# A change to a kernel

A Trainium2 kernel in raw Bass. Each change is traced through the code before it is run; then its result is given, and at the end why.

## The inputs

From the reference program:

~~~python
kernel_name = 'mk_decoder_postln_d2_seqx_r4_19e76b'
~~~

The reference program's inputs, by name, type and shape:

~~~text
x: float32 [4, 512, 512]
fside_BxS2xS2_0: float32 [4, 512, 512]
ctx_1024: float32 [4, 512, 256]
L0_attn_in_proj_w: float32 [2048, 512]
L0_attn_conv_w: float32 [1024, 4]
L0_attn_conv_b: float32 [1024]
L0_attn_x_proj_w: float32 [160, 1024]
L0_attn_dt_proj_w: float32 [1024, 128]
L0_attn_dt_proj_b: float32 [1024]
L0_attn_A_log: float32 [1024, 16]
L0_attn_D: float32 [1024]
L0_attn_out_proj_w: float32 [512, 1024]
L0_ffn_w_gate: float32 [2048, 512]
L0_ffn_w_up: float32 [2048, 512]
L0_ffn_w_down: float32 [512, 2048]
L1_attn_mu_x: float32 [512]
L1_attn_Wx1: float32 [512, 160]
L1_attn_Wx2: float32 [5, 32, 512]
L1_attn_Wr: float32 [512, 256]
L1_attn_Ww1: float32 [512, 64]
L1_attn_Ww2: float32 [64, 256]
L1_attn_bw: float32 [256]
L1_attn_Wk: float32 [512, 256]
L1_attn_Wv: float32 [512, 512]
L1_attn_Wg: float32 [512, 512]
L1_attn_bonus: float32 [32, 8]
L1_attn_gn_w: float32 [16]
L1_attn_gn_b: float32 [16]
L1_attn_Wo: float32 [512, 512]
L1_xattn_in_proj_w: float32 [512, 256]
L1_xattn_conv_w: float32 [512, 1, 4]
L1_xattn_conv_b: float32 [512]
L1_xattn_x_proj_w: float32 [48, 512]
L1_xattn_dt_proj_w: float32 [512, 16]
L1_xattn_dt_proj_b: float32 [512]
L1_xattn_A_log: float32 [512, 16]
L1_xattn_D: float32 [512]
L1_ffn_Wr: float32 [512, 8]
L1_ffn_Wg: float32 [8, 512, 352]
L1_ffn_Wu: float32 [8, 512, 352]
L1_ffn_Wd: float32 [8, 352, 512]
L1_ffn_Sg: float32 [512, 1408]
L1_ffn_Su: float32 [512, 1408]
L1_ffn_Sd: float32 [1408, 512]
L1_ffn_Wsg: float32 [512, 1]
~~~

## The kernel

This version passes the check below. Parts that the changes do not touch are left out, as marked.

~~~python
from contextlib import ExitStack, contextmanager
import concourse.bass as bass
from concourse import mybir
F32 = mybir.dt.float32
BF16 = mybir.dt.bfloat16
ALU = mybir.AluOpType
ACT = mybir.ActivationFunctionType
AX = mybir.AxisListType
P = 128
T = 512
KM = 4
B = 4
NST = 16
GRP = 4
SLOT = 1536
RING = 4
EPS_LN = 1e-5
EPS_Q = 1e-6
QMAX = 127.0
ROUND = 12582912.0
J0, KI0, TR0 = 8, 4, 128
J1, KI1, TR1 = 4, 2, 16
FFN_TILES = 16
# ... lines 24 to 32 stand in the diff
W_MOE = W_PREP0 + 8
NSLOTS = W_MOE + MOE_TILES
PARAMS = {}
_at = 0
for _name, _n in (("cw0", 4 * J0), ("cb0", J0), ("dtb0", J0), ("d0", J0), ("alog0", NST * J0),
                  ("cw1", 4 * J1), ("cb1", J1), ("dtb1", J1), ("d1", J1), ("alog1", NST * J1),
# ... lines 39 to 56 left out
class WeightStream:
    def __init__(self, source, ring, landed, used, first, skip=None):
        self.source, self.ring, self.landed, self.used = source, ring, landed, used
        self.first = first
# ... lines 61 to 70 left out
    def load_until(self, sp, slot, ahead, last):
        while self.issued < min(self.number(slot) + ahead, self.number(last)):
            n = self.issued
            if n >= RING:
                sp.wait_ge(self.used, n - RING + 1)
            source = self.first + n
            if self.skip and source >= self.skip[0]:
                source += self.skip[1] - self.skip[0]
            sp.dma_start(self.ring[:, n % RING, :, :], self.source[source]).then_inc(self.landed[n % RING], 16)
            self.issued += 1
    def wait(self, pe, slot):
        n = self.number(slot)
        pe.wait_ge(self.landed[n % RING], 16 * (n // RING + 1))
        return self.ring[:, n % RING, :, :]
    def done(self, slots=1):
        self.owed += slots
    def tell(self, product):
# ... lines 88 to 93 left out
        self.source, self.split, self.whole, self.parts, self.slots = source, split, whole, parts, slots
    def begin(self, sems):
        self.landed, self.stored = sems[0:RING], sems[RING:2 * RING]
# ... lines 97 to 126 left out
def high(x):
    flat = x.bitcast(BF16)
    if len(x.shape) == 3:
        return flat.rearrange("p k (t two) -> p k t two", two=2)[:, :, :, 1]
    return flat.rearrange("p (t two) -> p t two", two=2)[:, :, 1]
def low(engine, out, x):
    return engine.tensor_tensor(out, x, high(x), ALU.subtract)
def halves(region):
    return region.bitcast(BF16)
def product(k, pe, out, w, at, m, x_hi, x_lo, start, stop, rows=P, tell=False):
    rows = rows if isinstance(rows, slice) else slice(0, rows)
    w_hi, w_lo = w[rows, 0, at:at + m], w[rows, 1, at:at + m]
    mm = pe.matmul(out, w_hi, x_hi, start=start, stop=False)
    if tell:
        k.w.tell(mm)
    pe.matmul(out, w_hi, x_lo, start=False, stop=False)
# ... lines 143 to 279 stand in the diff
            pool.tensor_copy(rest_hi, rest[0]).then_inc(parted, 1)
            n = 1
            for rows, depth in ((slice(32, 64), 1), (slice(64, 96), 2)):
                for i in range(depth):
                    pool.wait_ge(parted, n)
                    pool.tensor_tensor(rest[1 - i][rows, :], rest[i][rows, :], rest_hi[rows, :], ALU.subtract).then_inc(parted, 1)
                    pool.wait_ge(parted, n + 1)
                    pool.tensor_copy(rest_hi[rows, :], rest[1 - i][rows, :]).then_inc(parted, 1)
# ... lines 288 to 338 stand in the diff
        y, dt, dtx, aneg = (k.y0, k.dt0, k.dtx0, k.a0) if which == 0 else (k.y1, k.dt1, k.dtx1, k.a1)
    groups = 0 if J is None else (NST // GRP) * J
    with ExitStack() as ctx:
        def sem(name):
            return k.sem(f"{tag}_{name}")
        if splitter:
            splitter.begin([sem(n) for n in splitter.SEMAPHORES])
# ... lines 346 to 348 left out
        gate_mm, up_mm, th, silu, hid, weighted, down = [sem(n) for n in ("gate_mm", "up_mm", "th", "silu", "hid", "weighted", "down")]
        hidlo, xsplit = sem("hidlo"), sem("xsplit")
        bc_mm, bc_in, decay, inp, scanned, read, half, summed = [
            sem(n) for n in ("bc_mm", "bc_in", "decay", "inp", "scanned", "read", "half", "summed")]
        blk = ctx.enter_context(nc.Block())
        t2, h2 = k.hid_t, k.hid_h
        bc = k.bc[:, :].rearrange("p (b s n t) -> p b s n t", b=2, s=2, n=GRP)
        xlo, hlo = (k.moe_xlo, k.moe_hlo) if gated else (k.ffn_xlo, k.ffn_hlo)
        def gate_slot(jt):
# ... lines 358 to 362 left out
        def _(sp):
            stream_block(k, sp, slot + tiles, last)
            if splitter:
                splitter.move(sp)
        @blk.tensor
        def _(pe):
            def broadcast(i):
                ng, r = divmod(i, 2 * GRP)
                row = (r // GRP) * NST + ng * GRP + r % GRP
# ... lines 372 to 375 left out
            def gate(jt):
                wt = k.w.wait(pe, slot + jt)
                if jt >= 2:
                    pe.wait_ge(silu, jt - 1)
                for c in range(KM):
                    mm = product(k, pe, gate_slot(jt), wt, c * P, P, high(k.xr[:, c, :]), xlo[:, c, :], c == 0, c == KM - 1)
                mm.then_inc(gate_mm, 1)
            def up(jt):
                wt = k.w.wait(pe, slot + jt)
                if jt >= 1:
                    pe.wait_ge(hid, jt)
                for c in range(KM):
                    mm = product(k, pe, up_bank, wt, (KM + c) * P, P, high(k.xr[:, c, :]), xlo[:, c, :], c == 0, c == KM - 1,
                                 tell=(c == 0))
                mm.then_inc(up_mm, 1)
            def down_proj(jt):
                wt = k.w.wait(pe, slot + jt)
# ... lines 393 to 419 left out
        def _(act):
# ... lines 421 to 434 left out
            rows = [] if J is None else list(range(2 * NST))
# ... lines 436 to 515 left out
        def _(pool):
            def inputs(s):
# ... lines 518 to 522 left out
                pool.tensor_tensor(h4, bc[:, ng % 2, 0, :, :], dtx[:, j, None, :].broadcast_to([P, GRP, T]), ALU.mult).then_inc(inp, 1)
            def add_output(s):
                for i in range(2):
                    pool.wait_ge(half, s + 1)
                    if s or i:
                        pool.wait_ge(summed, 2 * s + i)
                    pool.tensor_tensor(y[:, s % J, :], y[:, s % J, :], k.hh[s % 2][:, i * T:(i + 1) * T], ALU.add).then_inc(summed, 1)
            if groups:
                inputs(0)
            for step in range(max(tiles, groups)):
                if step + 1 < groups:
                    inputs(step + 1)
                for n in split_now(step):
                    if splitter.by_pool(n):
# ... lines 537 to 552 stand in the diff
                sp.wait_ge(stored, 16)
        @blk.tensor
        def _(pe):
            for c in range(KM):
                pe.wait_ge(res, c + 1)
                mm = pe.matmul(k.ps[:, 4, :] if not k.parts_high else k.ps[:, 0, :], k.meanmat[:], k.xc[:, c, :],
                               start=(c == 0), stop=(c == KM - 1))
                if c == 0:
                    k.w.tell(mm)
            mm.then_inc(mean, 1)
            for c in range(KM):
                pe.wait_ge(sq, c + 1)
                mm = pe.matmul(k.ps[:, 5, :] if not k.parts_high else k.ps[:, 1, :], k.meanmat[:], k.xr[:, c, :],
                               start=(c == 0), stop=(c == KM - 1))
            mm.then_inc(var, 1)
# ... lines 568 to 570 left out
        def _(act):
            for c in range(KM):
                act.wait_ge(cent, c + 1)
                act.activation(k.xr[:, c, :], k.xc[:, c, :], ACT.Square).then_inc(sq, 1)
            act.wait_ge(sq, KM)
            act.activation(k.warm, k.eps, ACT.Ln).then_inc(warm, 1)
            act.wait_ge(var, 1)
            act.activation(k.row[:], var_bank, ACT.Ln, bias=k.eps[:, 0:1]).then_inc(ln, 1)
            act.wait_ge(ln, 1)
            act.activation(k.row[:], k.row[:], ACT.Exp, scale=-0.5).then_inc(rs, 1)
        @blk.vector
        def _(dve):
            for c in range(KM):
                dve.tensor_tensor(k.xc[:, c, :], parts[c], k.xr[:, c, :], ALU.add).then_inc(res, 1)
            dve.wait_ge(mean, 1)
            for c in range(KM):
                dve.tensor_tensor(k.xc[:, c, :], k.xc[:, c, :], mean_bank, ALU.subtract).then_inc(cent, 1)
# ... lines 588 to 630 stand in the diff
        n = kt * P
        xs = R[:, 0:2048].rearrange("p (k t) -> p k t", t=T)[:, 0:kt, :]
        ws = R[:, 2048:4096].rearrange("p (k t) -> p k t", t=T)[:, 0:kt, :]
        q1 = R[:, 4096:8192].rearrange("p (c f) -> p c f", c=8)[:, :, 0:n]
        qb = R[:, 8192:10240].bitcast(BF16).rearrange("p (c f) -> p c f", c=8)[:, :, 0:n]
        qT = R[:, 10240:12288].bitcast(BF16).rearrange("p (s k t) -> p s k t", s=2, t=T)
        sm = R[:, 12288:12416]
        H = R[:, 12800:14848].rearrange("p (c t) -> p c t", t=T)
        A = k.xc[:, :, :]
        psb = k.ps[:, :, :].bitcast(BF16)
        def col(i, m=None):
# ... lines 642 to 650 stand in the diff
            step = [0]
            def chain(ins):
                step[0] += 1
# ... lines 654 to 661 stand in the diff
            chain(dve.tensor_scalar(col(1), col(1), EPS_Q, None, ALU.max))
            chain(dve.reciprocal(col(2), col(1)))
            dve.tensor_tensor(col(3), col(0), col(2), ALU.mult).then_inc(amax, 1)
            dve.wait_ge(sact, 2)
            chain(dve.tensor_scalar(col(4), col(3), EPS_Q, None, ALU.max))
            chain(dve.reciprocal(col(5), col(4)))
            for c in range(kt):
                dve.tensor_scalar(xs[:, c, :], xt[:, c, :], col(5)[:, c:c + 1], None, ALU.mult).then_inc(smooth, 1)
            for c in range(kt):
                dve.tensor_scalar(ws[:, c, :], wt[:, c, :], col(4)[:, c:c + 1], None, ALU.mult).then_inc(smooth, 1)
            for c in range(8):
                dve.wait_ge(turned, c + 1)
                dve.tensor_reduce(col(6, 8)[:, c:c + 1], k.ps[:, c, 0:n], AX.X, ALU.max, apply_absolute_value=True).then_inc(rmax, 1)
            dve.wait_ge(rmax, 8)
            chain(dve.tensor_scalar(col(7, 8), col(6, 8), EPS_Q, 1.0 / QMAX, ALU.max, ALU.mult))
            sc_ins = dve.reciprocal(col(8, 8), col(7, 8))
            sc_ins.then_inc(sc, 1)
            dve.wait_ge(sc, 1)
# ... lines 680 to 686 left out
            for oc in range(4):
                dve.wait_ge(mm_done, oc + 1)
                dst = H[:, oc, :] if hidden else A[:, oc, :]
# ... lines 690 to 738 left out
def mix_inputs(nc, k, slot, last):
    with ExitStack() as ctx:
        dl, mixed, msplit, zmm, zdone, zsplit = [k.sem(f"mixin_{n}") for n in ("delta", "mixed", "msplit", "zmm", "zdone", "zsplit")]
        blk = ctx.enter_context(nc.Block())
        @blk.sync
        def _(sp):
            stream_block(k, sp, slot + 1, last)
# ... lines 746 to 760 left out
        def _(pe):
            wt = k.w.wait(pe, slot)
# ... lines 763 to 771 left out
        def _(act):
            for i, rows in ((0, P), (1, 32)):
                act.wait_ge(zmm, i + 1)
                act.activation(k.z[0:rows, i, :], k.ps[0:rows, i, :], ACT.Tanh).then_inc(zdone, 1)
def mix_projections(nc, k, slot, last):
    with ExitStack() as ctx:
        mus, mult, added, msplit, outp, taken, lowr, lsplit, gth, gdone = [
            k.sem(f"mixp_{n}") for n in ("mus", "mult", "added", "msplit", "outp", "taken", "lowr", "lsplit", "gth", "gdone")]
        blk = ctx.enter_context(nc.Block())
        FIRST = {0: 0, 1: 2, 2: 5, 3: 7, 4: 11}
        @blk.sync
        def _(sp):
            stream_block(k, sp, slot + 7, last)
        @blk.tensor
        def _(pe):
# ... lines 787 to 791 left out
            def mixes(i):
                wt = k.w.wait(pe, slots[i])
                q = 32 * (i % 4)
                for f in range(KM):
                    if i >= 1:
                        pe.wait_ge(mult, (i - 1) * KM + f + 1)
                    product(k, pe, k.ps[:, f, :], wt, f * P, P, high(k.zrow(i)), k.zrow_lo(i), True, True,
                            rows=slice(q, q + 32)).then_inc(mus, 1)
# ... lines 800 to 851 left out
        def _(pool):
            for i in range(5):
                for f in range(KM):
                    pool.wait_ge(mult, i * KM + f + 1)
                    pool.tensor_tensor(k.mx[i % 2][:, f, :], k.mx[i % 2][:, f, :], k.xr[:, f, :], ALU.add).then_inc(added, 1)
# ... lines 857 to 877 left out
        blk = ctx.enter_context(nc.Block())
# ... lines 879 to 881 left out
        def _(sp):
            stream_block(k, sp, slots_end, last)
        @blk.scalar
        def _(act):
            for q in range(2):
                for i in range(4):
                    a = act.activation(k.da[q][:, i, 1:T], k.ew[:, q, 1:T], ACT.Exp, scale=-1.0)
                a.then_inc(decay, 1)
# ... lines 890 to 949 left out
def mix_output(nc, k, slot, last):
    with ExitStack() as ctx:
        bon, bv, osum, mean, cent, sq, var, ln, rs, nrm, aff, gat, gsplit = [
            k.sem(f"mixo_{n}") for n in ("bon", "bv", "osum", "mean", "cent", "sq", "var", "ln", "rs", "nrm", "aff", "gat", "gsplit")]
        warm = k.sem("mixo_warm")
        blk = ctx.enter_context(nc.Block())
        o = k.oo
        @blk.sync
        def _(sp):
            stream_block(k, sp, slot + 2, last)
        @blk.tensor
        def _(pe):
# ... lines 962 to 972 left out
            for c in range(KM):
                if c % 2 == 0:
                    wt = k.w.wait(pe, slot + c // 2)
# ... lines 976 to 1016 left out
def finish_mixer1(nc, k, slots_end, last):
    with ExitStack() as ctx:
        turned, th, zg, yz = [k.sem(f"x1_{n}") for n in ("turned", "th", "zg", "yz")]
        blk = ctx.enter_context(nc.Block())
        @blk.sync
        def _(sp):
            stream_block(k, sp, slots_end, last)
        @blk.tensor
        def _(pe):
            for c in range(4):
                for f in range(KM):
                    mm = pe.transpose(k.ps[:, c, f * P:(f + 1) * P], k.xr[:, f, c * P:(c + 1) * P], k.ident[:])
                mm.then_inc(turned, 1)
        @blk.scalar
        def _(act):
            for c in range(4):
                act.wait_ge(turned, c + 1)
                act.activation(k.xc[:, c, :], k.ps[:, c, :], ACT.Tanh, scale=0.5).then_inc(th, 1)
        @blk.vector
        def _(dve):
            for c in range(4):
                dve.wait_ge(th, c + 1)
                dve.scalar_tensor_tensor(out=k.xc[:, c, :], in0=k.xc[:, c, :], scalar=1.0, in1=k.ps[:, c, :],
                                         op0=ALU.add, op1=ALU.mult).then_inc(zg, 1)
                dve.wait_ge(zg, c + 1)
                dve.scalar_tensor_tensor(out=k.y1[:, c, :], in0=k.xc[:, c, :], scalar=0.5, in1=k.y1[:, c, :],
                                         op0=ALU.mult, op1=ALU.mult).then_inc(yz, 1)
def route(nc, k, slots_end, last):
    with ExitStack() as ctx:
        logits, st, ex, exd, sg, sgd, gates, gmm, gcopy = [
            k.sem(f"route_{n}") for n in ("logits", "st", "ex", "exd", "sg", "sgd", "gates", "gmm", "gcopy")]
        blk = ctx.enter_context(nc.Block())
        S = k.xc[:, 0, :]
# ... lines 1050 to 1052 left out
        def _(sp):
            stream_block(k, sp, slots_end, last)
# ... lines 1055 to 1072 left out
        def _(dve):
# ... lines 1074 to 1091 left out
            for i in range(2):
# ... lines 1093 to 1097 left out
                if i == 0:
                    chain(dve.scalar_tensor_tensor(out=buf(4), in0=buf(6), scalar=-2.0, in1=buf(4), op0=ALU.mult, op1=ALU.add))
            chain(dve.tensor_tensor(buf(6), buf(6), buf(7), ALU.add))
            chain(dve.tensor_tensor(buf(9, 9)[:, :, 0:NEXP], buf(6), buf(3), ALU.mult))
            dve.wait_ge(sgd, 1)
            dve.tensor_scalar(buf(9, 9)[:, :, NEXP:NEXP + 1], buf(8, 1), 1.0, 0.5, ALU.add, ALU.mult).then_inc(gates, 1)
        @blk.scalar
        def _(act):
            lg = k.ps[:, 0, 0:64].rearrange("p (c e) -> p c e", c=4)
            act.wait_ge(ex, 1)
            act.activation(buf(8, 1), lg[:, :, NEXP:NEXP + 1], ACT.Tanh, scale=0.5).then_inc(sgd, 1)
            act.activation(buf(0), buf(0), ACT.Exp).then_inc(exd, 1)
# ... lines 1110 to 1123 stand in the diff
            pool.memset(k.da[1][:, :, 0:1], 0.0).then_inc(ready, 1)
            pool.memset(k.eps[:], EPS_LN).then_inc(ready, 1)
        @blk.scalar
        def _(act):
            act.wait_ge(p_in, 32)
            act.activation(k.a0, k.a0, ACT.Exp)
            act.activation(k.a1, k.a1, ACT.Exp).then_inc(rate, 1)
        @blk.vector
        def _(dve):
            dve.wait_ge(p_in, 32)
# ... lines 1134 to 1138 left out
            dve.tensor_copy(k.identb, k.ident).then_inc(neg, 1)
            dve.wait_ge(rate, 1)
            dve.tensor_scalar(k.a0, k.a0, -1.0, None, ALU.mult)
            dve.tensor_scalar(k.a1, k.a1, -1.0, None, ALU.mult).then_inc(neg, 1)
# ... lines 1143 to 1145 left out
        blk = ctx.enter_context(nc.Block())
        @blk.sync
        def _(sp):
            splitter.move(sp)
        @blk.scalar
        def _(act):
            for n in range(len(splitter.slots)):
                splitter.high_part(act, n)
        @blk.vector
        def _(dve):
            for n in range(len(splitter.slots)):
                if not splitter.by_pool(n):
                    splitter.low_part(dve, n)
        @blk.gpsimd
        def _(pool):
            for n in range(len(splitter.slots)):
                if splitter.by_pool(n):
                    splitter.low_part(pool, n)
def decoder(nc, xT, guwT, ctxT, wstream, params, squares, out):
    with ExitStack() as ctx:
# ... lines 1166 to 1173 left out
        k.y0, k.gs0, k.dt0, k.dtx0 = [tiles(r0, i * 4096, 8) for i in range(4)]
# ... lines 1175 to 1178 left out
        k.y1, k.dt1, k.dtx1 = [tiles(r1, i * 2048, 4) for i in range(3)]
# ... lines 1180 to 1185 left out
        k.z_lo = halves(r1[:, 3072:3584]).rearrange("p (i t) -> p i t", t=T)
        k.zrow = lambda i: k.z[32 * (i % 4):32 * (i % 4) + 32, i // 4, :]
        k.zrow_lo = lambda i: k.z_lo[32 * (i % 4):32 * (i % 4) + 32, i // 4, :]
        k.lowrank_lo = halves(r0[0:64, 13312:13568])
        k.xr, k.xc = [sb(n, [P, KM, T]) for n in ("xr", "xc")]
        k.ctxT = sb("ctxTs", [P, 2, T])
        k.da = [sb(f"da{i}", [P, GRP, T]) for i in range(2)]
        k.hh = [sb(f"hh{i}", [P, GRP * T + 8]) for i in range(2)]
        k.bc = sb("bc", [P, 8192])
        k.mx = [tiles(k.bc, i * 2048, 4) for i in range(2)]
# ... lines 1196 to 1201 stand in the diff
        k.hid_h = [k.xc[:, 2 + i, :] for i in range(2)]
        k.row = sb("row", [P, T])
        k.bc_parts = sb("bc_parts", [96, T], BF16)
        k.sixteenth = sb("sixteenth", [P, 32], BF16)
# ... lines 1206 to 1208 left out
        k.params = sb("params_sb", [P, NPARAM])
        k.squares = sb("squares_sb", [P, 7, P])
        k.ident, k.meanmat, k.headmean = [k.squares[:, i, :] for i in range(3)]
        k.key_sum, k.key_rows = [[k.squares[:, 3 + 2 * i + q, :] for q in range(2)] for i in range(2)]
        k.identb = sb("identb", [P, P], BF16)
        def param(name):
            at, n = PARAMS[name]
# ... lines 1216 to 1222 left out
        k.ps = ctx.enter_context(nc.psum_tensor("ps", [P, 8, T], F32))[:, :, :]
        k.parts_high = False
        @contextmanager
        def cleared(weights_from=None, skip=None):
            with ExitStack() as own:
                held, outer = [], k.sem
                def sem(name):
                    held.append(own.enter_context(nc.semaphore(name)))
                    return held[-1]
                if weights_from is not None:
                    k.w = WeightStream(wsplit, ring, [sem(f"w_landed{i}") for i in range(RING)], sem("w_used"),
                                       weights_from, skip)
                k.sem = sem
                yield
                k.sem = outer
                with nc.Block() as blk:
                    @blk.gpsimd
                    def _(pool):
                        for s in held:
# ... lines 1242 to 1254 stand in the diff
        def sequence(b, ahead):
# ... lines 1256 to 1270 stand in the diff
                    mix_projections(nc, k, W_MIX + 1, last)
                with cleared():
                    mix_scan(nc, k, W_WO, last)
# ... lines 1274 to 1287 stand in the diff
def _cols(a, n):
    return a.reshape(n, P, -1).transpose(1, 0, 2).reshape(P, -1)
def _tiles(np, w, kt, ot, out_major=True):
    t = w.reshape(kt, P, ot, P)
    return (t.transpose(1, 2, 0, 3) if out_major else t.transpose(1, 0, 2, 3)).reshape(P, kt * ot * P)
def _slots(np, i):
    def pad(*parts):
        s = np.zeros((P, SLOT), np.float32)
        at = 0
        for p in parts:
            s[:p.shape[0], at:at + p.shape[1]] = p
            at += p.shape[1]
        return s
# ... lines 1301 to 1309 stand in the diff
                for j in range(n)]
    s += hidden(i["L0_ffn_w_gate"].T, i["L0_ffn_w_up"].T, i["L0_ffn_w_down"].T)
    wx2 = i["L1_attn_Wx2"]
    def at_rows(n):
        a = np.zeros((P, T), np.float32)
        a[32 * (n % 4):32 * (n % 4) + 32] = wx2[n]
        return a
    s += [pad(_cols(i["L1_attn_Wx1"], KM)),
          pad(at_rows(0), _tiles(np, i["L1_attn_Wr"], KM, 2)),
          pad(at_rows(1), _cols(i["L1_attn_Ww1"], KM), i["L1_attn_Ww2"]),
# ... lines 1320 to 1333 left out
def _params(np, i):
    v = {
# ... lines 1336 to 1343 left out
        "rank": np.tile(np.arange(NEXP, 0, -1, dtype=np.float32), (P, 1)),
    }
    return np.ascontiguousarray(np.concatenate([v[n].reshape(P, PARAMS[n][1]) for n in PARAMS], axis=1))
def kernel(**inputs):
# ... lines 1348 to 1351 left out
    turned = lambda a, kt: np.ascontiguousarray(a.transpose(0, 2, 1).reshape(B, kt, P, T).transpose(0, 2, 1, 3))
    xT = turned(i["x"], KM)
    own = [np.eye(32)[16 * q + np.arange(P) // 8] for q in range(2)]
    squares = np.stack([np.eye(P), np.full((P, P), 1 / T), np.tile(np.eye(32), (4, 4)) / 16, *(np.tile(m, (1, 4)) for m in own),
# ... lines 1356 to 1371 left out
~~~

## The check

Each version is built for the chip and then run in the instruction-level simulator with its race detector on. The run must end, and the outputs must be finite and agree with the reference within bounds. A version can fail by a data race, a semaphore race, a deadlock, NaN or inf, wrong values, a read of memory that it has not written, or a refusal by the build. The simulator fills memory that was never written with NaN and refuses most reads of bytes that still belong to an earlier tile.

## Change 1, to the kernel above

~~~diff
--- before.py
+++ after.py
@@ -24,9 +24,8 @@
 NEXP, FEXP = 8, 352
 MOE_TILES = 33
 ROUTED = NEXP * FEXP // P
-W_OUT0 = 0
-W_PREP1 = W_OUT0 + 3
-W_FFN = W_PREP1 + 2
+W_PREP1 = 0
+W_FFN = W_PREP1 + 5
 W_MIX = W_FFN + FFN_TILES
 W_WO = W_MIX + 8
 W_PREP0 = W_WO + 2
@@ -143,137 +142,195 @@
     return pe.matmul(out, w_lo, x_hi, start=False, stop=stop)
 def stream_block(k, sp, slots_end, last=NSLOTS):
     k.w.load_until(sp, slots_end, RING - 1, last)
-def prepare_scan(nc, k, which, slot, last):
+def prepare_scan(nc, k, which, slot, last, loads=()):
     J, KI, TR = ((J0, KI0, TR0), (J1, KI1, TR1))[which]
     xin = (k.xn, k.ctxT)[which]
     xlo = k.xn_lo[:, 0:KI, :]
     ylo = k.y_lo[:, 0:J, :]
     y, dt, dtx = (k.y0, k.dt0, k.dtx0) if which == 0 else (k.y1, k.dt1, k.dtx1)
-    gated = which == 0
-    NG = J if gated else 0
+    NG = J0 if which == 0 else 0
+    NM = J0 if which == 1 else 0
     tiles_per_slot = 3 if which == 0 else J
+    x_slot, low_slot, dt_slot, gate_slot, mixer_slots = (
+        (slot, slot + 3, slot + 4, slot + 5, None), (slot, slot + 2, slot + 2, None, (slot + 1, slot + 3, slot + 4)))[which]
+    first_bank = 4 * which
     cw, cb, dtb, dd = ((k.cw0, k.cb0, k.dtb0, k.d0), (k.cw1, k.cb1, k.dtb1, k.d1))[which]
     with ExitStack() as ctx:
         def sem(name):
             return k.sem(f"prep{which}_{name}")
-        x_in, padded, proj, copied, conv, th, xs = [sem(n) for n in ("x_in", "padded", "proj", "copied", "conv", "th", "xs")]
-        gth, gdone, xproj, low_in, dtp, zread = [sem(n) for n in ("gth", "gdone", "xproj", "low_in", "dtp", "zread")]
+        padded, proj, copied, tap, conv, th, xs = [sem(n) for n in ("padded", "proj", "copied", "tap", "conv", "th", "xs")]
+        gth, gdone, ts_mm, bcs_mm, ts_in, bcs_in = [sem(n) for n in ("gth", "gdone", "ts_mm", "bcs_mm", "ts_in", "bcs_in")]
+        dtp, absd, zread = [sem(n) for n in ("dtp", "absd", "zread")]
         spexp, spln, dtsum, dtxd, yinit = [sem(n) for n in ("spexp", "spln", "dtsum", "dtxd", "yinit")]
         xsplit, ysplit, tsplit, rep, part, parted = [sem(n) for n in ("xsplit", "ysplit", "tsplit", "rep", "part", "parted")]
+        mgate, msplit, loaded = [sem(n) for n in ("mgate", "msplit", "loaded")]
         scratch = k.bc[:, :]
         hp = [scratch[:, i * 516:i * 516 + 515] for i in range(2)]
-        v = [scratch[:, 1100 + i * T:1100 + (i + 1) * T] for i in range(2)]
-        tt = [scratch[:, 2200 + i * T:2200 + (i + 1) * T] for i in range(2)]
-        ts = scratch[0:TR, 3300:3300 + T]
+        v = [scratch[:, 1036 + i * T:1036 + (i + 1) * T] for i in range(3)]
+        tt = [scratch[:, 2572 + i * T:2572 + (i + 1) * T] for i in range(2)]
+        gt = [scratch[:, 7680:7680 + T], k.row]
+        ts = scratch[0:TR, 7168:7168 + T]
         ts_lo = halves(k.hh[0][0:TR, 0:T // 2])
         bcs = k.hh[0][0:2 * NST, 256:256 + T]
         rest = [k.hh[0][0:96, 768 + i * T:768 + (i + 1) * T] for i in range(2)]
         rest_hi = k.bc_parts
+        ym_lo = halves(k.dt0[:, 0:4, :].rearrange("p j t -> p (j t)")).rearrange("p (j t) -> p j t", t=T)
+        half = J // 2
         blk = ctx.enter_context(nc.Block())
         @blk.sync
         def _(sp):
-            if which == 0:
-                sp.dma_start(k.xn[:], k.x_src).then_inc(x_in, 16)
-            stream_block(k, sp, slot + (8 if which == 0 else 2), last)
+            k.w.load_until(sp, slot + 1, RING - 1, last)
+            for dst, src in loads:
+                sp.dma_start(dst, src).then_inc(loaded, 16)
+            stream_block(k, sp, slot + (8 if which == 0 else 5), last)
+            if loads:
+                sp.wait_ge(loaded, 16 * len(loads))
         @blk.tensor
         def _(pe):
-            if which == 0:
-                pe.wait_ge(x_in, 16)
+            wts = [None]
             def project(j):
-                n, first = (j, slot) if j < J else (j - J, slot + 5)
+                n, first = (j, x_slot) if j < J else (j - J, gate_slot)
                 if n % tiles_per_slot == 0:
                     wts[0] = k.w.wait(pe, first + n // tiles_per_slot)
                 at = (n % tiles_per_slot) * KI * P
                 for c in range(KI):
                     if j == 0:
                         pe.wait_ge(xsplit, c + 1)
-                    mm = product(k, pe, k.ps[:, j % 4, :], wts[0], at + c * P, P, high(xin[:, c, :]), xlo[:, c, :],
+                    mm = product(k, pe, k.ps[:, first_bank + j % 4, :], wts[0], at + c * P, P, high(xin[:, c, :]), xlo[:, c, :],
                                  c == 0, c == KI - 1, tell=(c == 0))
                 mm.then_inc(proj, 1)
                 if n % tiles_per_slot == tiles_per_slot - 1 or n == J - 1:
                     k.w.done()
-            wts = [None]
+            def mix(j):
+                pe.wait_ge(msplit, j + 1)
+                for m in range(KM):
+                    n = j * KM + m
+                    if n % 12 == 0:
+                        wts[0] = k.w.wait(pe, mixer_slots[n // 12])
+                    product(k, pe, k.ps[:, m, :], wts[0], (n % 12) * P, P, high(k.y0[:, j, :]), ym_lo[:, j, :],
+                            j == 0, j == J0 - 1, tell=True)
+                    if n % 12 == 11 or n == J0 * KM - 1:
+                        k.w.done()
             for j in range(J):
                 if j >= 4:
                     pe.wait_ge(copied, j - 3)
                 project(j)
-            s = slot + (3 if which == 0 else 1)
-            wt = k.w.wait(pe, s)
-            pe.wait_ge(ysplit, J)
+            for j in range(min(NM, 3)):
+                mix(j)
+            wt = k.w.wait(pe, low_slot)
             width = TR + 2 * NST
             for c in range(J):
+                pe.wait_ge(ysplit, c + 1)
+                mm = product(k, pe, k.ps[0:TR, 4, :], wt, c * width, TR, high(y[:, c, :]), ylo[:, c, :], c == 0, c == J - 1,
+                             tell=(c == 0))
+            mm.then_inc(ts_mm, 1)
+            for c in range(J):
                 mm = product(k, pe, k.ps[0:2 * NST, 5, :], wt, c * width + TR, 2 * NST, high(y[:, c, :]), ylo[:, c, :],
-                             c == 0, c == J - 1, tell=(c == 0))
-            mm.then_inc(xproj, 1)
-            for c in range(J):
-                mm = product(k, pe, k.ps[0:TR, 4, :], wt, c * width, TR, high(y[:, c, :]), ylo[:, c, :], c == 0, c == J - 1)
-            mm.then_inc(xproj, 1)
-            if which == 0:
+                             c == 0, c == J - 1)
+            mm.then_inc(bcs_mm, 1)
+            if low_slot != dt_slot:
                 k.w.done()
-                wt = k.w.wait(pe, slot + 4)
-            at = 0 if which == 0 else J * width
-            pe.wait_ge(low_in, 1)
-            pe.matmul(k.ps[0:96, 6, :], k.headmean[0:2 * NST, 0:96], bcs, start=True, stop=True).then_inc(rep, 1)
+            for j in range(3, min(NM, 4)):
+                mix(j)
+            if low_slot != dt_slot:
+                wt = k.w.wait(pe, dt_slot)
+            at = 0 if low_slot != dt_slot else J * width
             pe.wait_ge(tsplit, 1)
             for j in range(J):
-                if j >= 4:
+                if j == min(2, J - 1):
+                    pe.wait_ge(bcs_in, 1)
+                    pe.matmul(k.ps[0:96, 7, :], k.headmean[0:2 * NST, 0:96], bcs, start=True, stop=True).then_inc(rep, 1)
+                bank = j % 4
+                if which == 1:
+                    bank = 4 + j % 3
+                    if j >= 3:
+                        pe.wait_ge(zread, j - 2)
+                elif j >= 4:
                     pe.wait_ge(zread, j - 3)
-                mm = product(k, pe, k.ps[:, j % 4, :], wt, at + j * P, P, high(ts), ts_lo, True, True, rows=TR)
+                mm = product(k, pe, k.ps[:, bank, :], wt, at + j * P, P, high(ts), ts_lo, True, True, rows=TR)
                 mm.then_inc(dtp, 1)
             k.w.done()
+            for j in range(4, NM):
+                mix(j)
             for j in range(J, J + NG):
                 if j < J + 4:
                     pe.wait_ge(zread, j - 3)
                 else:
                     pe.wait_ge(gdone, j - 3 - J)
                 project(j)
+        def dt_bank(j):
+            return k.ps[:, j % 4 if which == 0 else 4 + j % 3, :]
         @blk.scalar
         def _(act):
+            def copy_x(j):
+                act.wait_ge(proj, j + 1)
+                if j >= 2:
+                    act.wait_ge(conv, 3 * (j - 1))
+                act.activation(hp[j % 2][:, 3:515], k.ps[:, first_bank + j % 4, :], ACT.Copy).then_inc(copied, 1)
+            def first_tap(j):
+                act.wait_ge(copied, j + 1)
+                if j >= 3:
+                    act.wait_ge(xs, j - 2)
+                act.activation(v[j % 3], hp[j % 2][:, 0:T], ACT.Identity, bias=cb[:, j:j + 1],
+                               scale=cw[:, 4 * j:4 * j + 1]).then_inc(tap, 1)
             def silu_tanh(j):
-                act.wait_ge(conv, 4 * (j + 1))
+                act.wait_ge(conv, 3 * (j + 1))
                 if j >= 2:
                     act.wait_ge(xs, j - 1)
-                act.activation(tt[j % 2], v[j % 2], ACT.Tanh).then_inc(th, 1)
-            act.wait_ge(padded, 1)
-            for j in range(J):
-                act.wait_ge(proj, j + 1)
-                if j >= 2:
-                    act.wait_ge(conv, 4 * (j - 1))
-                act.activation(hp[j % 2][:, 3:515], k.ps[:, j % 4, :], ACT.Copy).then_inc(copied, 1)
-                if j >= 1:
-                    silu_tanh(j - 1)
-            silu_tanh(J - 1)
-            act.wait_ge(xproj, 1)
-            act.activation(bcs, k.ps[0:2 * NST, 5, :], ACT.Copy).then_inc(low_in, 1)
-            act.wait_ge(xproj, 2)
-            act.activation(ts, k.ps[0:TR, 4, :], ACT.Copy).then_inc(low_in, 1)
-            act.wait_ge(rep, 1)
-            act.activation(rest[0], k.ps[0:96, 6, :], ACT.Copy, scale=256.0).then_inc(part, 1)
-            def softplus():
-                act.wait_ge(spexp, 2)
-                for i in range(2):
-                    act.activation(dt[:, i * J // 2:(i + 1) * J // 2, :], dt[:, i * J // 2:(i + 1) * J // 2, :], ACT.Ln,
-                                   bias=1.0).then_inc(spln, 1)
-            for j in range(J):
-                act.wait_ge(dtp, j + 1)
-                act.activation(dt[:, j, :], k.ps[:, j % 4, :], ACT.Abs, bias=dtb[:, j:j + 1])
-                act.activation(dtx[:, j, :], k.ps[:, j % 4, :], ACT.Relu, bias=dtb[:, j:j + 1]).then_inc(zread, 1)
-            act.wait_ge(zread, J)
-            half = J // 2
-            for i in range(2):
-                act.activation(dt[:, i * half:(i + 1) * half, :], dt[:, i * half:(i + 1) * half, :], ACT.Exp, scale=-1.0).then_inc(spexp, 1)
-            for j in range(NG):
+                act.activation(tt[j % 2], v[j % 3], ACT.Tanh).then_inc(th, 1)
+            def gate_tanh(j):
                 act.wait_ge(proj, J + j + 1)
                 if j >= 2:
                     act.wait_ge(gdone, j - 1)
-                act.activation(tt[j % 2], k.ps[:, (J + j) % 4, :], ACT.Tanh, scale=0.5).then_inc(gth, 1)
-                if j == NG // 2 - 1:
-                    softplus()
-            if not NG:
-                softplus()
+                act.activation(gt[j % 2], k.ps[:, (J + j) % 4, :], ACT.Tanh, scale=0.5).then_inc(gth, 1)
+            def skip_term(i):
+                act.wait_ge(dtxd, i + 1)
+                for j in range(i * half, (i + 1) * half):
+                    act.activation(y[:, j, :], y[:, j, :], ACT.Copy, scale=dd[:, j:j + 1]).then_inc(yinit, 1)
+            act.wait_ge(padded, 1)
+            for j in range(J):
+                copy_x(j)
+                if j >= 2:
+                    silu_tanh(j - 2)
+                first_tap(j)
+            silu_tanh(J - 2)
+            silu_tanh(J - 1)
+            act.wait_ge(ts_mm, 1)
+            act.activation(ts, k.ps[0:TR, 4, :], ACT.Copy).then_inc(ts_in, 1)
+            act.wait_ge(bcs_mm, 1)
+            act.activation(bcs, k.ps[0:2 * NST, 5, :], ACT.Copy).then_inc(bcs_in, 1)
+            for j in range(J):
+                if j == min(2, J - 1):
+                    act.wait_ge(rep, 1)
+                    act.activation(rest[0], k.ps[0:96, 7, :], ACT.Copy, scale=256.0).then_inc(part, 1)
+                act.wait_ge(dtp, j + 1)
+                act.activation(dt[:, j, :], dt_bank(j), ACT.Abs, bias=dtb[:, j:j + 1]).then_inc(absd, 1)
+            for i in range(2):
+                act.wait_ge(absd, (i + 1) * half)
+                act.activation(dt[:, i * half:(i + 1) * half, :], dt[:, i * half:(i + 1) * half, :], ACT.Exp, scale=-1.0).then_inc(spexp, 1)
+            for j in range(min(NG, 2)):
+                gate_tanh(j)
+            for i in range(2):
+                act.wait_ge(spexp, i + 1)
+                act.activation(dt[:, i * half:(i + 1) * half, :], dt[:, i * half:(i + 1) * half, :], ACT.Ln, bias=1.0).then_inc(spln, 1)
+            for j in range(2, min(NG, 4)):
+                gate_tanh(j)
+            skip_term(0)
+            for j in range(4, min(NG, 6)):
+                gate_tanh(j)
+            skip_term(1)
+            for j in range(6, NG):
+                gate_tanh(j)
         @blk.gpsimd
         def _(pool):
+            def mixer_low(j):
+                pool.wait_ge(mgate, j + 1)
+                low(pool, ym_lo[:, j, :], k.y0[:, j, :]).then_inc(msplit, 1)
+            for j in range(min(NM, 2)):
+                mixer_low(j)
             for j in range(J):
+                for n in range(2 * j + 2, min(NM, 2 * j + 4)):
+                    mixer_low(n)
                 pool.wait_ge(xs, j + 1)
                 low(pool, ylo[:, j, :], y[:, j, :]).then_inc(ysplit, 1)
             pool.wait_ge(part, 1)
@@ -288,51 +345,54 @@
                     n += 2
         @blk.vector
         def _(dve):
-            if which == 0:
-                dve.wait_ge(x_in, 16)
+            def mixer_gate(j):
+                dve.scalar_tensor_tensor(out=k.y0[:, j, :], in0=k.y0[:, j, :], scalar=0.5, in1=k.gs0[:, j, :],
+                                         op0=ALU.mult, op1=ALU.mult).then_inc(mgate, 1)
+            def finish_x(j):
+                dve.wait_ge(th, j + 1)
+                dve.scalar_tensor_tensor(out=y[:, j, :], in0=tt[j % 2], scalar=1.0, in1=v[j % 3],
+                                         op0=ALU.add, op1=ALU.mult).then_inc(xs, 1)
             for c in range(KI):
                 low(dve, xlo[:, c, :], xin[:, c, :]).then_inc(xsplit, 1)
             dve.memset(scratch[:, 0:3], 0.0)
             dve.memset(scratch[:, 516:519], 0.0).then_inc(padded, 1)
+            for j in range(min(NM, 2)):
+                mixer_gate(j)
             for j in range(J):
-                dve.wait_ge(copied, j + 1)
-                if j >= 2:
-                    dve.wait_ge(xs, j - 1)
-                dve.tensor_scalar(v[j % 2], hp[j % 2][:, 0:T], cw[:, 4 * j:4 * j + 1], cb[:, j:j + 1], ALU.mult, ALU.add).then_inc(conv, 1)
+                dve.wait_ge(tap, j + 1)
                 for c in range(1, 4):
-                    dve.wait_ge(conv, 4 * j + c)
-                    dve.scalar_tensor_tensor(out=v[j % 2], in0=hp[j % 2][:, c:c + T], scalar=cw[:, 4 * j + c:4 * j + c + 1],
-                                             in1=v[j % 2], op0=ALU.mult, op1=ALU.add).then_inc(conv, 1)
+                    if c > 1:
+                        dve.wait_ge(conv, 3 * j + c - 1)
+                    dve.scalar_tensor_tensor(out=v[j % 3], in0=hp[j % 2][:, c:c + T], scalar=cw[:, 4 * j + c:4 * j + c + 1],
+                                             in1=v[j % 3], op0=ALU.mult, op1=ALU.add).then_inc(conv, 1)
+                for n in range(2 * j + 2, min(NM, 2 * j + 4)):
+                    mixer_gate(n)
                 if j >= 1:
-                    dve.wait_ge(th, j)
-                    dve.scalar_tensor_tensor(out=y[:, j - 1, :], in0=tt[(j - 1) % 2], scalar=1.0, in1=v[(j - 1) % 2],
-                                             op0=ALU.add, op1=ALU.mult).then_inc(xs, 1)
-            dve.wait_ge(th, J)
-            dve.scalar_tensor_tensor(out=y[:, J - 1, :], in0=tt[(J - 1) % 2], scalar=1.0, in1=v[(J - 1) % 2],
-                                     op0=ALU.add, op1=ALU.mult).then_inc(xs, 1)
-            dve.wait_ge(low_in, 2)
+                    finish_x(j - 1)
+            finish_x(J - 1)
+            dve.wait_ge(ts_in, 1)
             low(dve, ts_lo, ts).then_inc(tsplit, 1)
+            for j in range(J):
+                dve.wait_ge(absd, j + 1)
+                dve.tensor_scalar(dtx[:, j, :], dt_bank(j), dtb[:, j:j + 1], 0.0, ALU.add, ALU.max).then_inc(zread, 1)
             def gate(j):
                 dve.wait_ge(gth, j + 1)
-                dve.scalar_tensor_tensor(out=k.gs0[:, j, :], in0=tt[j % 2], scalar=1.0, in1=k.ps[:, (J + j) % 4, :],
+                dve.scalar_tensor_tensor(out=k.gs0[:, j, :], in0=gt[j % 2], scalar=1.0, in1=k.ps[:, (J + j) % 4, :],
                                          op0=ALU.add, op1=ALU.mult).then_inc(gdone, 1)
             def rates(i):
-                part = slice(i * J // 2, (i + 1) * J // 2)
+                part = slice(i * half, (i + 1) * half)
                 dve.wait_ge(spln, i + 1)
                 dve.tensor_tensor(dt[:, part, :], dt[:, part, :], dtx[:, part, :], ALU.add).then_inc(dtsum, 1)
                 dve.wait_ge(dtsum, i + 1)
                 dve.tensor_tensor(dtx[:, part, :], dt[:, part, :], y[:, part, :], ALU.mult).then_inc(dtxd, 1)
-                dve.wait_ge(dtxd, i + 1)
-                for j in range(i * J // 2, (i + 1) * J // 2):
-                    dve.tensor_scalar(y[:, j, :], y[:, j, :], dd[:, j:j + 1], None, ALU.mult).then_inc(yinit, 1)
-            for j in range(NG // 2):
+            for j in range(min(NG, 2)):
                 gate(j)
-            if NG:
-                gate(NG // 2)
             rates(0)
-            for j in range(NG // 2 + 1, NG):
+            for j in range(2, min(NG, 4)):
                 gate(j)
             rates(1)
+            for j in range(4, NG):
+                gate(j)
 def hidden_and_scan(nc, k, tag, tiles, slot, which, gated, last, splitter=None):
     J = None if which is None else (J0, J1)[which]
     if which is not None:
@@ -537,16 +597,21 @@
                         splitter.low_part(pool, n)
                 if step < groups:
                     add_output(step)
-def layer_norm(nc, k, tag, parts, slots_end, last, store=None):
+def layer_norm(nc, k, tag, parts, slots_end, last, store=None, load=None):
     with ExitStack() as ctx:
         def sem(name):
             return k.sem(f"{tag}_{name}")
         warm = sem("warm")
-        res, mean, cent, sq, var, ln, rs, out, stored = [sem(n) for n in ("res", "mean", "cent", "sq", "var", "ln", "rs", "out", "stored")]
+        res, mean, cent, sq, var, ln, rs, out, stored, loaded = [
+            sem(n) for n in ("res", "mean", "cent", "sq", "var", "ln", "rs", "out", "stored", "loaded")]
         blk = ctx.enter_context(nc.Block())
         @blk.sync
         def _(sp):
+            if load is not None:
+                sp.dma_start(*load).then_inc(loaded, 16)
             stream_block(k, sp, slots_end, last)
+            if load is not None:
+                sp.wait_ge(loaded, 16)
             if store is not None:
                 sp.wait_ge(out, KM)
                 sp.dma_start(store, k.xr[:]).then_inc(stored, 16)
@@ -588,43 +653,12 @@
             dve.wait_ge(rs, 1)
             for c in range(KM):
                 dve.tensor_tensor(k.xr[:, c, :], k.xc[:, c, :], k.row[:], ALU.mult).then_inc(out, 1)
-def finish_mixer0(nc, k, slot, last):
-    with ExitStack() as ctx:
-        ygate, ysplit, res = k.sem("mix0_ygate"), k.sem("mix0_ysplit"), k.sem("mix0_res")
-        blk = ctx.enter_context(nc.Block())
-        @blk.sync
-        def _(sp):
-            stream_block(k, sp, slot + 3, last)
-            sp.dma_start(k.xr, k.x_now).then_inc(res, 16)
-            sp.wait_ge(res, 16)
-        @blk.vector
-        def _(dve):
-            for j in range(J0):
-                dve.scalar_tensor_tensor(out=k.y0[:, j, :], in0=k.y0[:, j, :], scalar=0.5, in1=k.gs0[:, j, :],
-                                         op0=ALU.mult, op1=ALU.mult).then_inc(ygate, 1)
-        @blk.gpsimd
-        def _(pool):
-            for j in range(J0):
-                pool.wait_ge(ygate, j + 1)
-                low(pool, k.y_lo[:, j, :], k.y0[:, j, :]).then_inc(ysplit, 1)
-        @blk.tensor
-        def _(pe):
-            for j in range(J0):
-                pe.wait_ge(ysplit, j + 1)
-                for m in range(KM):
-                    n = j * KM + m
-                    if n % 12 == 0:
-                        wt = k.w.wait(pe, slot + n // 12)
-                    product(k, pe, k.ps[:, m, :], wt, (n % 12) * P, P, high(k.y0[:, j, :]), k.y_lo[:, j, :],
-                            j == 0, j == J0 - 1, tell=True)
-                    if n % 12 == 11 or n == J0 * KM - 1:
-                        k.w.done()
-def quant_linear(nc, k, tag, kt, xt, wt, load, hidden, slots_end, last):
+def quant_linear(nc, k, tag, kt, xt, wt, hidden, slots_end, last):
     with ExitStack() as ctx:
         def sem(name):
             return k.sem(f"{tag}_{name}")
-        w_in, amax, st, sact, smooth, turned, rmax, sc, q, back, copied, mm_done, scale_bc, bc_copied, out, hth, hact = [
-            sem(n) for n in ("w_in", "amax", "st", "sact", "smooth", "turned", "rmax", "sc", "q", "back", "copied",
+        amax, st, sact, smooth, turned, rmax, sc, q, back, copied, mm_done, scale_bc, bc_copied, out, hth, hact = [
+            sem(n) for n in ("amax", "st", "sact", "smooth", "turned", "rmax", "sc", "q", "back", "copied",
                              "mm_done", "scale_bc", "bc_copied", "out", "hth", "hact")]
         blk = ctx.enter_context(nc.Block())
         R = k.r0
@@ -642,9 +676,6 @@
             return sm[:, i * 8:i * 8 + (kt if m is None else m)]
         @blk.sync
         def _(sp):
-            if load is not None:
-                for dst, src in load:
-                    sp.dma_start(dst, src).then_inc(w_in, 16)
             stream_block(k, sp, slots_end, last)
         @blk.vector
         def _(dve):
@@ -654,8 +685,6 @@
                 ins.then_inc(st, 1)
                 dve.wait_ge(st, step[0])
             dve.tensor_reduce(col(0), xt, AX.X, ALU.max, apply_absolute_value=True).then_inc(amax, 1)
-            if load is not None:
-                dve.wait_ge(w_in, 16 * len(load))
             dve.tensor_reduce(col(1), wt, AX.X, ALU.max, apply_absolute_value=True).then_inc(amax, 1)
             dve.wait_ge(amax, 2)
             chain(dve.tensor_scalar(col(0), col(0), EPS_Q, None, ALU.max))
@@ -1110,14 +1139,17 @@
             for e in range(NEXP + 1):
                 act.wait_ge(gmm, e + 1)
                 act.activation(k.gates[:, e, :], k.ps[:, 1 + e % 4, :], ACT.Copy).then_inc(gcopy, 1)
-def set_constants(nc, k, params_src, squares_src):
+def set_constants(nc, k, params_src, squares_src, loads):
     with ExitStack() as ctx:
-        p_in, ready, rate, neg = [k.sem(f"const_{n}") for n in ("p_in", "ready", "rate", "neg")]
+        p_in, ready, rate, neg, loaded = [k.sem(f"const_{n}") for n in ("p_in", "ready", "rate", "neg", "loaded")]
         blk = ctx.enter_context(nc.Block())
         @blk.sync
         def _(sp):
             sp.dma_start(k.params[:], params_src).then_inc(p_in, 16)
             sp.dma_start(k.squares[:], squares_src).then_inc(p_in, 16)
+            for dst, src in loads:
+                sp.dma_start(dst, src).then_inc(loaded, 16)
+            sp.wait_ge(loaded, 16 * len(loads))
         @blk.gpsimd
         def _(pool):
             pool.memset(k.da[0][:, :, 0:1], 0.0)
@@ -1196,6 +1228,7 @@
         k.mx_lo = [halves(k.bc[:, 4096 + i * 1024:5120 + i * 1024]).rearrange("p (c t) -> p c t", t=T) for i in range(2)]
         k.vv_lo = k.mx_lo[0]
         k.xn = tiles(k.bc, 4096, 4)
+        k.guw = k.xn
         k.xn_lo = halves(k.bc[:, 6144:7168]).rearrange("p (c t) -> p c t", t=T)
         k.y_lo = halves(k.hh[1][:, 0:2048]).rearrange("p (c t) -> p c t", t=T)
         k.hid_t = [k.xc[:, i, :] for i in range(2)]
@@ -1242,13 +1275,12 @@
                             pool.sem_clear(s)
         k.sem = None
         with cleared(W_PREP0):
-            set_constants(nc, k, params, squares)
+            set_constants(nc, k, params, squares, [(k.xn, xT[0]), (k.ctxT, ctxT[0])])
             ring_parts = [ring[:, i, :, :] for i in range(RING)]
             spare = lambda region: [region[:, i * SLOT:(i + 1) * SLOT] for i in range(RING)]
             split_weights(nc, k, WeightSplitter(wstream, wsplit, spare(r1), ring_parts, range(W_PREP0, W_MOE)))
-            k.x_src = xT[0]
             prepare_scan(nc, k, 0, W_PREP0, W_MOE)
-            others = [*range(W_OUT0, W_PREP0), *range(W_MOE, NSLOTS)]
+            others = [*range(W_PREP1, W_PREP0), *range(W_MOE, NSLOTS)]
             hidden_and_scan(nc, k, "first", 0, W_MOE, 0, False, W_MOE,
                             WeightSplitter(wstream, wsplit, spare(r1), ring_parts, others))
         banks = [k.ps[:, c, :] for c in range(KM)]
@@ -1256,15 +1288,12 @@
             last = NSLOTS
             with cleared(0, None if ahead else (W_PREP0, W_MOE)):
                 with cleared():
-                    k.x_now = xT[b]
-                    finish_mixer0(nc, k, W_OUT0, last)
-                    layer_norm(nc, k, "ln0", banks, W_PREP1, last)
-                    guw = k.bc[:, 0:KM * T].rearrange("p (c t) -> p c t", t=T)
-                    quant_linear(nc, k, "q0", KM, k.xr, guw, [(guw, guwT[b]), (k.ctxT, ctxT[b])], True, W_PREP1, last)
-                    quant_linear(nc, k, "q1", 2, k.xc[:, 0:2, :], k.ctxT, None, False, W_PREP1, last)
-                    layer_norm(nc, k, "ln1", [k.xc[:, c, :] for c in range(KM)], W_PREP1, last)
+                    prepare_scan(nc, k, 1, W_PREP1, last, [(k.xr, xT[b]), (k.guw, guwT[b])])
+                    layer_norm(nc, k, "ln0", banks, W_FFN, last)
+                    quant_linear(nc, k, "q0", KM, k.xr, k.guw, True, W_FFN, last)
+                    quant_linear(nc, k, "q1", 2, k.xc[:, 0:2, :], k.ctxT, False, W_FFN, last)
+                    layer_norm(nc, k, "ln1", [k.xc[:, c, :] for c in range(KM)], W_FFN, last)
                 with cleared():
-                    prepare_scan(nc, k, 1, W_PREP1, last)
                     hidden_and_scan(nc, k, "ffn", FFN_TILES, W_FFN, 1, False, last)
                     layer_norm(nc, k, "ln2", banks, W_MIX, last)
                     mix_inputs(nc, k, W_MIX, last)
@@ -1274,14 +1303,15 @@
                     mix_output(nc, k, W_WO, last)
                     layer_norm(nc, k, "ln3", banks, W_PREP0, last)
                     finish_mixer1(nc, k, W_PREP0, last)
-                    layer_norm(nc, k, "ln4", [k.y1[:, c, :] for c in range(KM)], W_PREP0, last)
+                    layer_norm(nc, k, "ln4", [k.y1[:, c, :] for c in range(KM)], W_PREP0, last,
+                               load=(k.xn, xT[b + 1]) if ahead else None)
                 with cleared():
                     if ahead:
-                        k.x_src = xT[b + 1]
                         prepare_scan(nc, k, 0, W_PREP0, last)
                     route(nc, k, W_MOE, last)
                     hidden_and_scan(nc, k, "moe", MOE_TILES, W_MOE, 0 if ahead else None, True, last)
-                    layer_norm(nc, k, "ln5", banks, last, last, store=out[b])
+                    layer_norm(nc, k, "ln5", banks, last, last, store=out[b],
+                               load=(k.ctxT, ctxT[b + 1]) if ahead else None)
         with nc.Fori(0, B - 1) as b:
             sequence(b, True)
         sequence(B - 1, False)
@@ -1301,9 +1331,11 @@
     def split(w, cols, n):
         return [pad(w[:, j * cols:min((j + 1) * cols, w.shape[1])]) for j in range(n)]
     by_v = lambda w: w.reshape(T, 32, 16).transpose(0, 2, 1).reshape(T, T)
-    s = split(_tiles(np, i["L0_attn_out_proj_w"].T, J0, KM, False), SLOT, 3)
-    s += [pad(_tiles(np, i["L1_xattn_in_proj_w"].T, 2, 4)),
-          pad(_cols(i["L1_xattn_x_proj_w"].T, 4), i["L1_xattn_dt_proj_w"].T)]
+    mixer0 = split(_tiles(np, i["L0_attn_out_proj_w"].T, J0, KM, False), SLOT, 3)
+    s = [pad(_tiles(np, i["L1_xattn_in_proj_w"].T, 2, 4)),
+         mixer0[0],
+         pad(_cols(i["L1_xattn_x_proj_w"].T, 4), i["L1_xattn_dt_proj_w"].T),
+         *mixer0[1:]]
     def hidden(g, u, d):
         n = g.shape[1] // P
         return [pad(_tiles(np, g[:, j * P:(j + 1) * P], KM, 1), _tiles(np, u[:, j * P:(j + 1) * P], KM, 1), d[j * P:(j + 1) * P])
~~~

### Trace

1. The hunks in order.
 - Slot constants: `W_PREP1 = 0`, `W_FFN = W_PREP1 + 5`; the mixer-0 output weights join the prep-1 slots.
 - `prepare_scan`: a `loads` argument, `first_bank = 4 * which`, three `v` buffers, `gt`, `ts` moved to 7168, `ym_lo` in `dt0`, semaphores `tap`, `ts_in`, `bcs_in`, `absd`, `mgate`, `msplit`, `loaded`; mixer 0 (`mix`) is folded in for which=1 on banks 0-3.
 - `layer_norm`: an optional `load`. `finish_mixer0` is removed. `quant_linear` loses its loads. `set_constants` gains loads.
 - `decoder`: `k.guw = k.xn`; the call order puts prep 1 before ln0. Host packing interleaves `mixer0` slots.

2. Slots for which=1 are x=0, low=dt=2, mixers=(1, 3, 4). The host list is in_proj, mixer0[0], x_proj plus dt_proj, mixer0[1], mixer0[2]; this agrees. PE use order: slot 0, slot 1 (`mix(0..2)`, n=0..11), slot 2, slot 3 while slot 2 is held, then slot 4 at n=24 (`mix(6)`). `done` calls come in the order 0, 1, 2, 3, 4. `load_until(sp, slot + 1, RING - 1, last)` issues n=0..3 without a `used` wait, so slot 3 can land while slot 2 is held. `wts[0]` still holds slot 3 in `mix(4)`, since the low and dt products use `wt`. No hang here.

3. Does scratch in `k.bc` overlap? hp is 0..1031, v 1036..2571, tt 2572..3595, xn/guw 4096..6143, xn_lo 6144..7167, ts 7168..7679, gt[0] 7680..8191. All are disjoint, so the guw DMA in prep 1 touches nothing in use. `gt[1]` is `k.row`, used only when NG is 8.

4. Who writes the moved reads? `xn`: `set_constants` for b=0, ln4's `load` afterwards. `ctxT`: `set_constants`, then ln5's `load`. `xr` and `guw`: prep 1's `loads`, ended by `sp.wait_ge(loaded, 16 * len(loads))` before the block closes. ln0 reads xr and q0 reads guw in later blocks.

5. Do q0 and q1 destroy prep 1's results? Their scratch is `R = k.r0` columns 0..14847, and `A` is xc. y1, dt1, dtx1 sit in r1 at 0..6143, and `bc_parts` is its own tensor. q1 only reads ctxT in the printed lines. `ym_lo` covers dt0[:, 0:4], 2048 fp32 words or 8 x 512 bf16, and r0's dt0 is not an operand of which=1.

6. Convolution for which=0, j=0, 4, 7. `first_tap(j)` waits `copied` j+1, and `xs` j-2 before reusing v[j%3]: j=4 waits xs>=2, so x(1), the earlier user of v[1], is finished. `copy_x(4)` waits conv>=9, which covers x(2)'s taps on hp[0]. At DVE step 7, `finish_x(6)` needs th 7; the Scalar engine gives it in `silu_tanh(J - 2)`, which waits conv 21, reached at DVE step 6. Nothing circular appears.

7. PSUM for which=1, banks in PE order. Projections j=0..3 go to banks 4..7. `ts` goes to bank 4 after ysplit>=1, which follows xs, th, conv, tap and copied for j=0. `bcs` goes to bank 5 after all four ysplit counts. Both reuses are ordered. Banks 0..3 hold only mixer sums, so `first_mm` in banks 4..7 cannot clear their bits.

8. The dt products: `bank = 4 + j % 3`, with `zread` waited only for j>=3. j=0 writes bank 4. Has the Scalar engine finished reading `ts` there? `pe.wait_ge(tsplit, 1)` follows `dve.wait_ge(ts_in, 1)`, and `ts_in` is raised by that copy. Ordered.

9. j=1 writes bank 5, all 128 partitions. The previous reader there is `act.activation(bcs, k.ps[0:2 * NST, 5, :], ACT.Copy).then_inc(bcs_in, 1)`. Which wait orders them? `pe.wait_ge(bcs_in, 1)` sits under `if j == min(2, J - 1)`; J=4 gives 2, so it executes after the j=1 product is issued. The Scalar engine does `ts` first and `bcs` second, so `tsplit`, derived from `ts_in`, says nothing about the later copy.

10. Is there an indirect path for step 9? Between `bcs_mm` and j=1, PE runs `mix(3)`, which waits msplit>=4. That comes from Pool after mgate 3 and 4 on DVE, and the mixer gates read y0 and gs0 only. The slot-3 wait is on a DMA. j=0's product waits tsplit only. `absd` and `zread` come from Scalar work after the bcs copy, but PE first waits `zread` at j=3. No path carries `bcs_in` to j=1.

11. In time, `mix(3)`'s 12 matmuls usually give the Scalar copy room, but that is no order: if the copy is late, `start=True` overwrites B and C under it. The Trainium skill's PSUM page states that TensorE writing and ScalarE reading one bank and quadrant at once is an error that hardware does not arbitrate, and that engines need a semaphore between them. Partitions 0..31 of bank 5 are shared here.

12. Does which=0 have the same gap? There dt uses `j % 4`, banks 0..3, while ts, bcs and rep use 4, 5 and 7. Not there; the set-up and first scan get past this point.

13. Remaining dt banks for which=1. j=2 is bank 6, whose projection was copied before ysplit reached 3. rep uses bank 7, copied before ysplit 4. j=3 is bank 4 after zread>=1; DVE's read of that bank follows `absd`, so Scalar and Vector do not meet there either.

14. The tail: `skip_term(i)` waits `dtxd` i+1 before scaling y in place, and PE's reads of y end before `tsplit` and dtp. The Exp waits absd, the Ln waits spexp, and `rates` waits spln. Gates in which=0: project 8 waits zread 5, freeing bank 0. These hold.

15. Forecast: one fault stands, the unordered pair on bank 5 between the Scalar copy of `bcs` and the j=1 dt matmul in prep 1. It lacks an ordering edge on every schedule, so the race detector should report it in the first sequence; damaged values would need an unlucky timing. Detection by ordering rather than by overlap is the remaining uncertainty.

Verdict before the run: it fails with a data race (chance of passing: 7 in 100).

### Result

The version failed with a data race.

~~~text
PsumBankConflict: PSUM bank conflict (core 0): Activation READ(ps) and the earlier PE WRITE(ps) both use PSUM bank 5, partitions 0-31, and nothing orders them: the earlier instruction is PE instruction #399 and engine Activation is only synchronized with PE instructions through #381.
Prior Instruction I-2478 :  PE Matmult out=[dt.float32@ps_set+2560:[[4096, 128], [1, 512]]] in=[dt.bfloat16@bc_set+14337:[[16384, 16], [2, 512]], dt.bfloat16@ring_set+8000:[[12288, 16], [1, 128]]] start_tensor_calc=False stop_tensor_calc=True tile_size=(32, 128) tile_position=(0, 0)  update:S[prep1_dtp]++1
Current Instruction I-2576 : ACT Activation wait:S[prep1_bcs_mm]>=1 out=[dt.float32@hh0_set+256:[[2056, 32], [1, 512]]] in=[dt.float32@ps_set+2560:[[4096, 32], [1, 512]], 0, 1, 0] func=ActivationFunctionType.Copy  update:S[prep1_bcs_in]++1
~~~

## Trying a fix

Step 9: the message's PE write to bank 5 updates `prep1_dtp`; the Activation read updates `prep1_bcs_in`. The `bcs_in` wait must precede j=1. A kindred gap: for which=1, `rates` reads `dtx` while only `zread` 1 of 4 is ordered, so it needs its own wait.

~~~diff
--- before.py
+++ after.py
@@ -238,6 +238,7 @@
             pe.wait_ge(tsplit, 1)
             for j in range(J):
+                if j == 1:
+                    pe.wait_ge(bcs_in, 1)
                 if j == min(2, J - 1):
-                    pe.wait_ge(bcs_in, 1)
                     pe.matmul(k.ps[0:96, 7, :], k.headmean[0:2 * NST, 0:96], bcs, start=True, stop=True).then_inc(rep, 1)
                 bank = j % 4
@@ -383,4 +384,5 @@
                 part = slice(i * half, (i + 1) * half)
                 dve.wait_ge(spln, i + 1)
+                dve.wait_ge(zread, J)
                 dve.tensor_tensor(dt[:, part, :], dt[:, part, :], dtx[:, part, :], ALU.add).then_inc(dtsum, 1)
                 dve.wait_ge(dtsum, i + 1)
~~~

The PE wait now stands before the j=1 product, and its increment needs only `bcs_mm`, already issued, so no cycle forms. The replicating matmul at j=2 stays behind the same wait. In `rates`, all J `zread` increments come from earlier Vector instructions, so that wait ends too. Neither wait takes space. The remaining risk is a second fault in later blocks or left-out lines that the first race hid. Chance of passing: 82 in 100.

The patched version passed the check.

The run confirms that the bank 5 report is gone; it was in the simulator, not on a chip. The `bcs_in` wait cures the fault. It gives up the overlap of j=1 with the `bcs` copy, also in which=0, where the dt banks need no such order. "Needs only `bcs_mm`" is false: `act.wait_ge(ts_mm, 1)` stands before it, also issued earlier. The `zread` wait was not tested alone; `(i + 1) * half` would do.

## Why change 1 failed

The rule comes from the message and the Trainium skill's PSUM page: accesses by two engines to one bank and quadrant need an order. Before the change the dt products used `j % 4`, banks 0 to 3, and both low copies raised `low_in`, whose count of 2 stood before `tsplit`.

On a chip the PSUM page gives a collision error and wrong data if the two overlap, or B and C lost if the write lands first; whether timing hits it is not run.

The trace in hindsight. Steps 9 and 10 decided it.

Step 3, "hp is 0..1031": hp[1] ends at 516 + 514 = 1030; harmless.

Step 14, "These hold", misses that in prep 1 `rates` reads dtx, written by the same Vector queue, with no wait that covers all the `zread` counts it needs. The Trainium skill's Vector page says DRAIN does not make such a read safe, though one intervening op removed the stale read; here two other Vector ops lie between the last write of each half and its read, so harm is unlikely and not run. The patched version adds that wait. The same step's claim that PE's reads of y end before `tsplit` is false for the `bcs` products: they follow `ts_mm`, and `tsplit` does not wait for them; they do end before `dtp`, through which `dtxd` comes, so `skip_term` is still safe.

The result settles step 15's doubt: the checker judges by ordering. The message names the PE write as the earlier of the two accesses, so this run gives no support to "usually" in step 11 or to "unlucky timing" in step 15. Step 2 leans on the left-out `number`.

To carry over. When a wait is moved later or a product is given another PSUM bank, list every bank that is written before the wait, and find for each the chain of waits covering its last access by another engine; a wait on an earlier copy by that engine does not cover a later one.
